# A change to a kernel

A Trainium2 kernel in raw Bass. Each change is traced through the code before it is run; then its result is given, and at the end why.

## The kernel

This version passes the check below. Parts that the changes do not touch are left out, as marked.

~~~python
from contextlib import ExitStack
import numpy as np
import concourse.bass as bass
from concourse import mybir
F32 = mybir.dt.float32
F32R = mybir.dt.float32r
BF16 = mybir.dt.bfloat16
F16 = mybir.dt.float16
ALU = mybir.AluOpType
ACT = mybir.ActivationFunctionType
AX = mybir.AxisListType.X
NB = 8
NT = 16
D = 512
DH = 128
FF = 2048
SCALE = float(1.0 / np.sqrt(128))
TOPK = 54
MAGIC = 1536.0
MASK = -float(2.0 ** 126)
class Lane:
    def __init__(self, eng, name, sem):
        self.e = eng
        self.name = name
        self.sem = sem
        self.n = 0
        self.seen = {}
    def wait(self, *tokens):
        for t in tokens:
            if t is not None and self.seen.get(t[0], 0) < t[2]:
                self.seen[t[0]] = t[2]
                self.e.wait_ge(t[1], t[2])
    def sig(self, ins):
        self.n += 1
        ins.then_inc(self.sem, 1)
        return (self.name, self.sem, self.n)
class Slot:
    def __init__(self, name, sem):
        self.name = name
        self.sem = sem
        self.n = 0
    def go(self, lane, out, in_):
        self.n += 16
        lane.e.dma_start(out, in_).then_inc(self.sem, 16)
        return (self.name, self.sem, self.n)
def block_kernel(nc, a, out):
    with ExitStack() as top:
        sem = lambda n: top.enter_context(nc.semaphore(n))
        V = Lane(nc.vector, "v", sem("s_v"))
        A = Lane(nc.scalar, "a", sem("s_a"))
        G = Lane(nc.gpsimd, "g", sem("s_g"))
        P = Lane(nc.tensor, "p", sem("s_p"))
        S = Lane(nc.sync, "s", sem("s_s"))
        slot = lambda n: Slot(n, sem("d_" + n))
        ot_dram = nc.dram_tensor("ot_scratch", (NT, 4, 128, 2, 512), F32, kind="Internal").ap()
        x2_dram = nc.dram_tensor("x2_scratch", (NT, 128, D), F32, kind="Internal").ap()
        def sb(stack, name, shape, dt):
            return stack.enter_context(nc.sbuf_tensor(name, shape, dt))
        banks = [top.enter_context(nc.psum_tensor(f"bank{i}", [128, 512], F32)) for i in range(4)]
        quad = top.enter_context(nc.psum_tensor("quad", [128, 4, 512], F32))
        idf = sb(top, "idf", [128, 128], F32)
        idb = sb(top, "idb", [128, 128], BF16)
        idh = sb(top, "idh", [128, 128], F16)
# ... lines 64 to 72 left out
        def everyone(*tokens):
            for lane in (V, A, G, P, S):
                lane.wait(*tokens)
        everyone(t_id, t_const)
        def split(raw, hi, lo, ready, hi_on):
            if hi_on == "a":
                A.wait(*ready)
                t = A.sig(nc.scalar.copy(hi, raw))
            else:
                V.wait(*ready)
                t = V.sig(nc.vector.tensor_copy(hi, raw))
            V.wait(t, *ready)
            u = V.sig(nc.vector.tensor_tensor(lo, raw, hi.bitcast(F32), ALU.subtract))
            return t, u
        def rstd_of(var_eps, rs):
            return G.sig(nc.gpsimd.tensor_tensor(rs, var_eps, half[:, 0:var_eps.shape[1]], ALU.pow))
        def attention():
# ... lines 90 to 136 left out
            PT = [sb(st, f"PT{j}", [128, 2, 512], F32R) for j in range(2)]
            OT = [sb(st, f"OT{j}", [128, 512], F32R) for j in range(2)]
# ... lines 139 to 186 left out
            def ln_b(b, t):
                j = 4 * b + 2 + t
                x = stg[:, j % 2, :]
                V.wait(ev["ln rs", j])
                ev["ln", j] = V.sig(nc.vector.tensor_scalar(x, x, mv[:, 2 * t:2 * t + 1], rs[:, t:t + 1],
                                                            ALU.subtract, ALU.mult))
# ... lines 193 to 388 left out
            NBLK = 8 * NB
# ... lines 390 to 464 left out
        def here(*more):
            return [(x.name, x.sem, x.n) for x in (P, V, A, G)] + list(more)
# ... lines 467 to 486 left out
        def quantise(x, amax, col, xh, ready):
            V.wait(*ready)
            V.wait(V.sig(nc.vector.tensor_scalar(col[:, 0:1], amax, 1e-5, None, ALU.max)))
            V.wait(V.sig(nc.vector.reciprocal(col[:, 1:2], col[:, 0:1])))
            V.wait(V.sig(nc.vector.tensor_scalar(col[:, 2:3], col[:, 1:2], 127.0, None, ALU.mult)))
            return V.sig(nc.vector.tensor_scalar(xh, x, col[:, 2:3], MAGIC, ALU.mult, ALU.add))
# ... lines 493 to 497 left out
            gam = sb(st, "gam", [128, 2, 8], F32)
# ... lines 499 to 522 left out
            xn = sb(st, "xn", [128, 512], F32)
            xh = sb(st, "xh", [128, 512], F16)
# ... lines 525 to 527 left out
            hh = sb(st, "hh", [128, 2048], F16)
            hT = sb(st, "hT", [128, 2048], BF16)
            cl = sb(st, "cl", [128, 2, 32], F32)
# ... lines 531 to 536 left out
            def loads(n):
                if n >= NT:
                    return
                S.wait(ev.get(("out", n - 3)))
                ev["x", n] = d_x[n % 3].go(S, xr[:, n % 3, :], a["x"][n])
                for g in range(4):
                    c = 4 * n + g
                    S.wait(ev.get(("y mm", c - 6)))
                    ev["ot", c] = d_ot[c % 6].go(S, ot[:, c % 6].bitcast(F32), ot_dram[n, g])
# ... lines 546 to 609 left out
                ev["hh", n] = V.sig(nc.vector.tensor_scalar(hh[:], vq[:], MAGIC, None, ALU.add))
# ... lines 611 to 623 left out
            def down(n):
                c = cl[:, n % 2, :]
                P.wait(ev["hT", n], ev.get(("x2", n - 1)))
                for k in range(16):
                    m = nc.tensor.matmul(bM[:], hT[:, k * 128:k * 128 + 128], w2[:, k * 512:k * 512 + 512],
                                         start=(k == 0), stop=(k == 15))
                ev["down", n] = P.sig(m)
                V.wait(ev["down", n])
                x = xr[:, n % 3, :]
                ev["x2", n] = V.sig(nc.vector.scalar_tensor_tensor(x, bM[:], c[:, 23:24], x, ALU.mult, ALU.add))
                S.wait(ev["x2", n])
                ev["out", n] = d_o[n % 3].go(S, x2_dram[n], x)
# ... lines 636 to 655 left out
        def layer1(start):
# ... lines 657 to 663 left out
            co = sb(st, "co", [128, 16], F32)
# ... lines 665 to 701 left out
            lnw = sb(st, "lnw", [128, 2048], F32)
            xs = sb(st, "xs", [128, 2, 2, 512], F32)
            x3 = sb(st, "x3", [128, 2, 2, 512], F32)
            cn = sb(st, "cn", [128, 2, 2, 512], F32)
            kT = [sb(st, f"akT{j}", [128, 4, 256], F32R) for j in range(2)]
            vv = [sb(st, f"avv{j}", [128, 2, 512], F32R) for j in range(2)]
            xn = sb(st, "axn", [128, 512], F32)
            xT = [sb(st, f"axT{j}", [128, 4, 256], F32R) for j in range(2)]
            qT = [sb(st, f"aqT{j}", [128, 4, 256], F32R) for j in range(2)]
            oT = qT
            pT = [sb(st, f"apT{j}", [128, 2, 256], F32R) for j in range(2)]
            sc = sb(st, "sc", [128, 2, 256], F32)
            wk = sb(st, "wk", [128, 256], F32)
            pm = sb(st, "pm", [128, 2, 256], F32)
            fn = sb(st, "fn", [128, 512], F32)
            xh = sb(st, "bxh", [128, 512], F16)
            xq = sb(st, "bxq", [128, 512], BF16)
            sg = sb(st, "sg", [128, 2, 512], F32)
            h = sb(st, "bh", [128, 2048], F32)
            hw = sb(st, "bhw", [128, 2048], F32)
            hh = sb(st, "bhh", [128, 2048], F16)
            hT = sb(st, "bhT", [128, 2048], BF16)
            cl = sb(st, "bcl", [128, 2, 2, 64], F32)
# ... lines 725 to 731 left out
            d_x = [slot("l_x0"), slot("l_x1"), slot("l_x2"), slot("l_x3")]
            d_o = [slot("l_o0"), slot("l_o1"), slot("l_o2"), slot("l_o3")]
            ev = {}
            fr = {"bT": None, "A0": None, "A1": None, "bM": None}
            def loads(b):
                for t in range(2):
                    n = 2 * b + t
                    S.wait(ev.get(("x3", n - 4)))
                    ev["x", n] = d_x[n % 4].go(S, xs[:, b % 2, t, :], x2_dram[n])
            def ctx(b):
                for c, (src, dst) in enumerate((("ctxT", kT), ("ctx", vv))):
                    for t in range(2):
                        S.wait(ev.get(("cn free", c, t)))
                        tl = d_c[2 * c + t].go(S, cn[:, c, t, :], a[src][2 * b + t])
                        if c == 0:
                            r = cn[:, 0, t, :].rearrange("p (k n) -> p k n", k=4)
                            d0, d1 = (dst[j][:, :, t * 128:t * 128 + 128] for j in range(2))
                            prior = ev.get(("s done", b - 1))
                        else:
                            r = cn[:, 1, t, :]
                            d0, d1 = (dst[j][:, t, :] for j in range(2))
                            prior = ev.get(("o mm", b - 1))
                        _, u = split(r, d0, d1, [tl, prior], "v")
                        ev["cn free", c, t] = ev["ctx", b] = u
            def stats(n, x, ready, c):
                V.wait(*ready)
                V.wait(V.sig(nc.vector.bn_stats(c[:, 0:6], x)))
                V.wait(V.sig(nc.vector.bn_aggr(c[:, 6:8], c[:, 0:6])))
                G.wait(V.sig(nc.vector.tensor_scalar(c[:, 8:9], c[:, 7:8], 1e-5, None, ALU.add)))
                return rstd_of(c[:, 8:9], c[:, 9:10])
            def xa(b):
                for t in range(2):
                    n = 2 * b + t
                    c = cl[:, b % 2, t, :]
                    x = xs[:, b % 2, t, :]
                    V.wait(stats(n, x, [ev["x", n]], c), ev.get("xn free"))
                    tn = V.sig(nc.vector.tensor_scalar(xn[:], x, c[:, 6:7], c[:, 9:10], ALU.subtract, ALU.mult))
                    P.wait(tn, fr["bT"])
                    for k in range(4):
                        m = nc.tensor.transpose(bT[:, k * 128:k * 128 + 128], xn[:, k * 128:k * 128 + 128], idf[:])
                    tp = P.sig(m)
                    ev["xn free"] = tp
                    s = slice(t * 128, t * 128 + 128)
                    _, u = split(bT[:].rearrange("p (k n) -> p k n", k=4), xT[0][:, :, s], xT[1][:, :, s],
                                 [tp, ev.get(("q mm", b - 1))], "a")
                    fr["bT"] = ev["xT", b] = u
            def xb(b):
                P.wait(ev["xT", b])
                for j in range(2):
                    P.wait(fr[f"A{j}"])
                    for mm in range(2):
                        m0 = (2 * j + mm) * 128
                        n = 0
                        for p, q in ((0, 0), (1, 0), (0, 1)):
                            for k in range(4):
                                m = nc.tensor.matmul(bA[j][:, mm * 256:mm * 256 + 256], wq[p][:, k, m0:m0 + 128],
                                                     xT[q][:, k, :], start=(n == 0), stop=(n == 11))
                                n += 1
                    tp = P.sig(m)
                    d = [qT[i][:, 2 * j:2 * j + 2, :] for i in range(2)]
                    _, u = split(bA[j][:].rearrange("p (m n) -> p m n", m=2), d[0], d[1],
                                 [tp, ev.get(("y mm", 2 * b - 1))], "a")
                    fr[f"A{j}"] = ev["qT", b] = u
                ev["q mm", b] = tp
            def xc(b, t):
                n = 2 * b + t
                c = cl[:, b % 2, t, :]
                P.wait(ev["qT", b], ev["ctx", b], fr[f"A{t}"])
                i = 0
                for p, q in ((0, 0), (1, 0), (0, 1)):
                    for k in range(4):
                        m = nc.tensor.matmul(bA[t][:, 0:256], qT[p][:, k, t * 128:t * 128 + 128], kT[q][:, k, :],
                                             start=(i == 0), stop=(i == 11))
                        i += 1
                tp = P.sig(m)
                ev["s mm", n] = tp
                if t:
                    ev["s done", b] = tp
                s = sc[:, t, :]
                V.wait(tp, ev.get(("exp", n - 2)))
                ts = V.sig(nc.vector.tensor_scalar(s, bA[t][:, 0:256], co[:, 11:12], None, ALU.mult))
                fr[f"A{t}"] = ts
                V.wait(ts)
                V.wait(V.sig(nc.vector.max(c[:, 16:24], s)))
                ts = V.sig(nc.vector.tensor_scalar(s, s, c[:, 16:17], None, ALU.subtract))
                A.wait(ts, ev.get(("pm", n - 2)), ev.get(("p turn", b - 1)))
                te = A.sig(nc.scalar.activation(pm[:, t, :], s, ACT.Exp))
                ev["exp", n] = te
                V.wait(ts)
                src = s
                for r in range(7):
                    V.wait(V.sig(nc.vector.max(c[:, 24:32], src)))
                    if r < 6:
                        V.wait(V.sig(nc.vector.match_replace(wk[:], c[:, 24:32], src, -3.0e38)))
                        src = wk[:]
                thr = c[:, 24 + (TOPK - 49):25 + (TOPK - 49)]
                V.wait(te)
                V.wait(V.sig(nc.vector.scalar_tensor_tensor(pm[:, t, :], s, thr, pm[:, t, :], ALU.is_ge, ALU.mult,
                                                            accum_out=c[:, 32:33])))
                V.wait(V.sig(nc.vector.reciprocal(c[:, 33:34], c[:, 32:33])))
                ev["pm", n] = V.sig(nc.vector.tensor_scalar(pm[:, t, :], pm[:, t, :], c[:, 33:34], None, ALU.mult))
            def xd(b):
                P.wait(ev["pm", 2 * b], ev["pm", 2 * b + 1], fr["bT"])
                for k in range(2):
                    for t in range(2):
                        o = k * 256 + t * 128
                        m = nc.tensor.transpose(bT[:, o:o + 128], pm[:, t, k * 128:k * 128 + 128], idf[:])
                tp = P.sig(m)
                ev["p turn", b] = tp
                _, u = split(bT[:].rearrange("p (k n) -> p k n", k=2), pT[0][:], pT[1][:],
                             [tp, ev.get(("o mm", b - 1))], "a")
                fr["bT"] = ev["pT", b] = u
            def xe(b):
                P.wait(ev["pT", b])
                for j in range(2):
                    P.wait(fr[f"A{j}"])
                    for mm in range(2):
                        m0 = (2 * j + mm) * 128
                        n = 0
                        for p, q in ((0, 0), (1, 0), (0, 1)):
                            for k in range(2):
                                m = nc.tensor.matmul(bA[j][:, mm * 256:mm * 256 + 256], vv[p][:, k, m0:m0 + 128],
                                                     pT[q][:, k, :], start=(n == 0), stop=(n == 5))
                                n += 1
                    tp = P.sig(m)
                    d = [oT[i][:, 2 * j:2 * j + 2, :] for i in range(2)]
                    _, u = split(bA[j][:].rearrange("p (m n) -> p m n", m=2), d[0], d[1], [tp, ev["s done", b]], "a")
                    fr[f"A{j}"] = ev["oT", b] = u
                ev["o mm", b] = tp
            def xf(b, t):
                n = 2 * b + t
                P.wait(ev["oT", b], fr[f"A{t}"])
                i = 0
                for p, q in ((0, 0), (1, 0), (0, 1)):
                    for k in range(4):
                        m = nc.tensor.matmul(bA[t][:], oT[p][:, k, t * 128:t * 128 + 128], wo[q][:, k, :],
                                             start=(i == 0), stop=(i == 11))
                        i += 1
                tp = P.sig(m)
                ev["y mm", n] = tp
                V.wait(tp, ev.get(("out", n - 4)))
                fr[f"A{t}"] = ev["x3", n] = V.sig(nc.vector.tensor_tensor(x3[:, b % 2, t, :], bA[t][:],
                                                                          xs[:, b % 2, t, :], ALU.add))
            def fa(n):
                b, t = divmod(n, 2)
                c = cl[:, b % 2, t, :]
                x = x3[:, b % 2, t, :]
                V.wait(stats(n, x, [ev["x3", n]], c))
                V.wait(V.sig(nc.vector.tensor_scalar(fn[:], x, c[:, 6:7], c[:, 9:10], ALU.subtract, ALU.mult)))
                tm = V.sig(nc.vector.tensor_reduce(c[:, 10:11], fn[:], AX, ALU.max, apply_absolute_value=True))
                tq = quantise(fn[:], c[:, 10:11], c[:, 11:14], xh[:], [tm, ev.get(("xt", n - 1))])
                V.sig(nc.vector.tensor_scalar(c[:, 34:35], c[:, 11:12], 1.0 / 127, gam[:, 0, 0:1], ALU.mult, ALU.mult))
                ev["cg", n] = V.sig(nc.vector.tensor_scalar(c[:, 35:36], c[:, 11:12], 1.0 / 127, gam[:, 1, 0:1],
                                                            ALU.mult, ALU.mult))
                P.wait(tq, fr["bT"])
                bank = bT[:].bitcast(F16)
                for k in range(4):
                    m = nc.tensor.transpose(bank[:, k * 128:k * 128 + 128], xh[:, k * 128:k * 128 + 128], idh[:])
                tp = P.sig(m)
                ev["xt", n] = tp
                A.wait(tp, ev.get(("g mm", n - 1)))
                fr["bT"] = ev["xq", n] = A.sig(nc.scalar.activation(xq[:], bank[:, 0:512], ACT.Copy, bias=-MAGIC))
            def fb(n):
                b, t = divmod(n, 2)
                c = cl[:, b % 2, t, :]
                P.wait(ev["xq", n])
                for j in range(4):
                    u = 2 * (j % 2)
                    P.wait(ev.get(("gu", u)))
                    for w, o in ((wg, 0), (wu, 1)):
                        for k in range(4):
                            m = nc.tensor.matmul(quad[:, u + o, :], xq[:, k * 128:k * 128 + 128],
                                                 w[:, k * 2048 + j * 512:k * 2048 + j * 512 + 512],
                                                 start=(k == 0), stop=(k == 3))
                        tp = P.sig(m)
                        if o == 0:
                            A.wait(tp, ev["cg", n], ev.get(("gu", u)))
                            ta = A.sig(nc.scalar.activation(sg[:, j % 2, :], quad[:, u, :], ACT.Silu,
                                                            scale=c[:, 34:35]))
                    V.wait(tp, ta, ev.get(("ssq", n - 1)), ev.get(("hw", n - 1)))
                    ev["gu", u] = V.sig(nc.vector.scalar_tensor_tensor(h[:, j * 512:j * 512 + 512], quad[:, u + 1, :],
                                                                       c[:, 35:36], sg[:, j % 2, :], ALU.mult,
                                                                       ALU.mult))
                ev["g mm", n] = tp
                G.wait(ev["gu", 2], ev["gu", 0], ev.get(("hh", n - 1)), ev.get(("ssq", n - 1)))
                ev["hw", n] = G.sig(nc.gpsimd.tensor_tensor(hw[:], h[:], lnw[:], ALU.mult))
                A.wait(ev["gu", 2], ev["gu", 0], ev.get(("ht", n - 1)))
                ev["ssq", n] = A.sig(nc.scalar.activation(hh[:], h[:], ACT.Square, accum_out=c[:, 36:37]))
                V.wait(ev["ssq", n])
                V.wait(V.sig(nc.vector.tensor_scalar(c[:, 37:38], c[:, 36:37], 1.0 / 2048, 1e-6, ALU.mult, ALU.add)))
                G.wait((V.name, V.sem, V.n))
                ev["rms", n] = rstd_of(c[:, 37:38], c[:, 38:39])
            def fc(n):
                b, t = divmod(n, 2)
                c = cl[:, b % 2, t, :]
                V.wait(ev["rms", n], ev["hw", n])
                V.wait(V.sig(nc.vector.tensor_reduce(c[:, 39:40], hw[:], AX, ALU.max, apply_absolute_value=True)))
                V.wait(V.sig(nc.vector.tensor_scalar(c[:, 40:41], c[:, 39:40], c[:, 38:39], 1e-5, ALU.mult, ALU.max)))
                V.wait(V.sig(nc.vector.reciprocal(c[:, 41:42], c[:, 40:41])))
                V.sig(nc.vector.tensor_scalar(c[:, 43:44], c[:, 40:41], 1.0 / 127, gam[:, 2, 0:1], ALU.mult, ALU.mult))
                V.wait(V.sig(nc.vector.tensor_scalar(c[:, 42:43], c[:, 41:42], 127.0, c[:, 38:39], ALU.mult, ALU.mult)))
                ev["hh", n] = V.sig(nc.vector.tensor_scalar(hh[:], hw[:], c[:, 42:43], MAGIC, ALU.mult, ALU.add))
            def fd(n):
                b, t = divmod(n, 2)
                c = cl[:, b % 2, t, :]
                P.wait(ev["hh", n])
                bank = bT[:].bitcast(F16)
                for j in range(2):
                    P.wait(fr["bT"])
                    for k in range(8):
                        m = nc.tensor.transpose(bank[:, k * 128:k * 128 + 128],
                                                hh[:, (8 * j + k) * 128:(8 * j + k) * 128 + 128], idh[:])
                    tp = P.sig(m)
                    A.wait(tp, ev.get(("down", n - 1)))
                    fr["bT"] = A.sig(nc.scalar.activation(hT[:, j * 1024:j * 1024 + 1024], bank, ACT.Copy, bias=-MAGIC))
                ev["ht", n] = tp
                P.wait(fr["bT"], fr["bM"])
                for k in range(16):
                    m = nc.tensor.matmul(bM[:], hT[:, k * 128:k * 128 + 128], wd[:, k * 512:k * 512 + 512],
                                         start=(k == 0), stop=(k == 15))
                ev["down", n] = P.sig(m)
                V.wait(ev["down", n])
                x = x3[:, b % 2, t, :]
                fr["bM"] = V.sig(nc.vector.scalar_tensor_tensor(x, bM[:], c[:, 43:44], x, ALU.mult, ALU.add))
                S.wait(fr["bM"])
                ev["out", n] = d_o[n % 4].go(S, out[n], x)
            loads(0)
            for b in range(NB + 1):
                x_ = b < NB
                f_ = b >= 1
                n = 2 * (b - 1)
                if x_:
                    if b + 1 < NB:
                        loads(b + 1)
                    ctx(b)
                    xa(b)
                if f_:
                    fa(n)
                if x_:
                    xb(b)
                if f_:
                    fb(n)
                if x_:
                    xc(b, 0)
                    xc(b, 1)
                if f_:
                    fc(n)
                    fa(n + 1)
                    fd(n)
                    fb(n + 1)
                if x_:
                    xd(b)
                    xe(b)
                if f_:
                    fc(n + 1)
                    fd(n + 1)
                if x_:
                    xf(b, 0)
                    xf(b, 1)
            S.wait(*[ev["out", n] for n in range(NT - 4, NT)])
# ... lines 992 to 998 left out
def kernel(**inputs):
# ... lines 1000 to 1004 left out
    ctx = f["ctx_2048"].reshape(NT, 128, D)
    inv = (1.0 / np.float32(10000.0) ** (np.arange(0, 128, 2, dtype=np.float32) / np.float32(128))).astype(np.float32)
    fr = np.outer(np.arange(256, dtype=np.float32), inv).astype(np.float32)
# ... lines 1008 to 1012 left out
    row = lambda w: np.broadcast_to(w[None], (128, 128))
# ... lines 1014 to 1044 left out
    aps = {k[3:]: nc.dram_tensor(k, v.shape, mybir.dt.from_np(v.dtype), kind="ExternalInput").ap()
           for k, v in arrays.items()}
    out = nc.dram_tensor("out_0", (NT, 128, D), F32, kind="ExternalOutput").ap()
# ... lines 1048 to 1051 left out
~~~

## The check

Each version is built for the chip and then run in the instruction-level simulator with its race detector on. The run must end, and the outputs must be finite and agree with the reference within bounds. A version can fail by a data race, a semaphore race, a deadlock, NaN or inf, wrong values, a read of memory that it has not written, or a refusal by the build. The simulator fills memory that was never written with NaN and refuses most reads of bytes that still belong to an earlier tile. The race detector takes semaphore waits and drains, with what follows from them, as order. Queue order serves between TensorE's matmuls and transposes, except in the row-tile case below; on another engine it does not order a compute instruction's write after an earlier compute instruction's read, whatever the distance. It also counts as data races, when nothing orders them, two engines on one PSUM bank and 32-partition quadrant, reads included; two matmuls from different row tiles of one tiling mode into one bank and quadrant; and two Pool instructions in which different Q7 cores both read or both write the same 16 partitions, the cores being counted from each operand's start partition. A wait on an engine's compute instruction covers its earlier compute instructions. Most reads of SBUF or PSUM bytes last written under another tensor's name are refused, padding included.

## Change 1, to the kernel above

~~~diff
--- before.py
+++ after.py
@@ -700,18 +700,17 @@
                                                  ALU.mult, ALU.mult))
             V.wait(t_co)
             lnw = sb(st, "lnw", [128, 2048], F32)
-            xs = sb(st, "xs", [128, 2, 2, 512], F32)
-            x3 = sb(st, "x3", [128, 2, 2, 512], F32)
+            xs = sb(st, "xs", [128, 5, 2, 512], F32)
             cn = sb(st, "cn", [128, 2, 2, 512], F32)
             kT = [sb(st, f"akT{j}", [128, 4, 256], F32R) for j in range(2)]
             vv = [sb(st, f"avv{j}", [128, 2, 512], F32R) for j in range(2)]
-            xn = sb(st, "axn", [128, 512], F32)
+            xn = sb(st, "axn", [128, 2, 512], F32)
             xT = [sb(st, f"axT{j}", [128, 4, 256], F32R) for j in range(2)]
             qT = [sb(st, f"aqT{j}", [128, 4, 256], F32R) for j in range(2)]
-            oT = qT
+            oT = [sb(st, f"aoT{j}", [128, 4, 256], F32R) for j in range(2)]
             pT = [sb(st, f"apT{j}", [128, 2, 256], F32R) for j in range(2)]
             sc = sb(st, "sc", [128, 2, 256], F32)
-            wk = sb(st, "wk", [128, 256], F32)
+            wk = sb(st, "wk", [128, 2, 256], F32)
             pm = sb(st, "pm", [128, 2, 256], F32)
             fn = sb(st, "fn", [128, 512], F32)
             xh = sb(st, "bxh", [128, 512], F16)
@@ -719,9 +718,10 @@
             sg = sb(st, "sg", [128, 2, 512], F32)
             h = sb(st, "bh", [128, 2048], F32)
             hw = sb(st, "bhw", [128, 2048], F32)
+            junk = sb(st, "junk", [128, 512], BF16)
             hh = sb(st, "bhh", [128, 2048], F16)
             hT = sb(st, "bhT", [128, 2048], BF16)
-            cl = sb(st, "bcl", [128, 2, 2, 64], F32)
+            cl = sb(st, "bcl", [128, 5, 2, 64], F32)
             bA = [banks[0], banks[1]]
             bM, bT = banks[2], banks[3]
             d_l = slot("l_ln")
@@ -729,52 +729,94 @@
             V.wait(t_ln)
             G.wait(t_ln)
             d_c = [slot("l_c0"), slot("l_c1"), slot("l_c2"), slot("l_c3")]
-            d_x = [slot("l_x0"), slot("l_x1"), slot("l_x2"), slot("l_x3")]
-            d_o = [slot("l_o0"), slot("l_o1"), slot("l_o2"), slot("l_o3")]
+            d_x = [slot(f"l_x{j}") for j in range(10)]
+            d_o = [slot(f"l_o{j}") for j in range(10)]
             ev = {}
             fr = {"bT": None, "A0": None, "A1": None, "bM": None}
+            queues = {}
+            def start_q(key, gen):
+                queues[key] = gen
+            def pull(key):
+                if next(queues[key], "end") == "end":
+                    del queues[key]
+            def fill(count):
+                for _ in range(count):
+                    if not queues:
+                        return
+                    key = next(iter(queues))
+                    gen = queues.pop(key)
+                    if next(gen, "end") != "end":
+                        queues[key] = gen
+            def finish(key):
+                while key in queues:
+                    pull(key)
+                    other = [k for k in queues if k != key]
+                    if key in queues and other:
+                        k = other[0]
+                        gen = queues.pop(k)
+                        if next(gen, "end") != "end":
+                            queues[k] = gen
+            def col(n):
+                return cl[:, n // 2 % 5, n % 2, :]
+            def row(n):
+                return xs[:, n // 2 % 5, n % 2, :]
             def loads(b):
+                if b >= NB:
+                    return
                 for t in range(2):
                     n = 2 * b + t
-                    S.wait(ev.get(("x3", n - 4)))
-                    ev["x", n] = d_x[n % 4].go(S, xs[:, b % 2, t, :], x2_dram[n])
-            def ctx(b):
-                for c, (src, dst) in enumerate((("ctxT", kT), ("ctx", vv))):
-                    for t in range(2):
-                        S.wait(ev.get(("cn free", c, t)))
-                        tl = d_c[2 * c + t].go(S, cn[:, c, t, :], a[src][2 * b + t])
-                        if c == 0:
-                            r = cn[:, 0, t, :].rearrange("p (k n) -> p k n", k=4)
-                            d0, d1 = (dst[j][:, :, t * 128:t * 128 + 128] for j in range(2))
-                            prior = ev.get(("s done", b - 1))
-                        else:
-                            r = cn[:, 1, t, :]
-                            d0, d1 = (dst[j][:, t, :] for j in range(2))
-                            prior = ev.get(("o mm", b - 1))
-                        _, u = split(r, d0, d1, [tl, prior], "v")
-                        ev["cn free", c, t] = ev["ctx", b] = u
-            def stats(n, x, ready, c):
+                    S.wait(ev.get(("out", n - 10)))
+                    ev["x", n] = d_x[n % 10].go(S, row(n), x2_dram[n])
+            def ctx(b, c):
+                if b < 0 or b >= NB:
+                    return
+                src, dst = (("ctxT", kT), ("ctx", vv))[c]
+                for t in range(2):
+                    S.wait(ev.get(("cn free", c, t)))
+                    tl = d_c[2 * c + t].go(S, cn[:, c, t, :], a[src][2 * b + t])
+                    if c == 0:
+                        r = cn[:, 0, t, :].rearrange("p (k n) -> p k n", k=4)
+                        d0, d1 = (dst[j][:, :, t * 128:t * 128 + 128] for j in range(2))
+                        prior = ev.get(("s mm", 2 * b - 1))
+                    else:
+                        r = cn[:, 1, t, :]
+                        d0, d1 = (dst[j][:, t, :] for j in range(2))
+                        prior = ev.get(("o mm", b - 1))
+                    A.wait(tl, prior)
+                    th = A.sig(nc.scalar.copy(d0, r))
+                    G.wait(tl, th)
+                    u = G.sig(nc.gpsimd.tensor_tensor(d1, r, d0.bitcast(F32), ALU.subtract))
+                    ev["cn free", c, t] = ev["ctx", b, c] = u
+            def stats(x, ready, c):
                 V.wait(*ready)
-                V.wait(V.sig(nc.vector.bn_stats(c[:, 0:6], x)))
-                V.wait(V.sig(nc.vector.bn_aggr(c[:, 6:8], c[:, 0:6])))
+                t = V.sig(nc.vector.bn_stats(c[:, 0:6], x))
+                yield
+                V.wait(t)
+                t = V.sig(nc.vector.bn_aggr(c[:, 6:8], c[:, 0:6]))
+                yield
+                V.wait(t)
                 G.wait(V.sig(nc.vector.tensor_scalar(c[:, 8:9], c[:, 7:8], 1e-5, None, ALU.add)))
-                return rstd_of(c[:, 8:9], c[:, 9:10])
-            def xa(b):
-                for t in range(2):
-                    n = 2 * b + t
-                    c = cl[:, b % 2, t, :]
-                    x = xs[:, b % 2, t, :]
-                    V.wait(stats(n, x, [ev["x", n]], c), ev.get("xn free"))
-                    tn = V.sig(nc.vector.tensor_scalar(xn[:], x, c[:, 6:7], c[:, 9:10], ALU.subtract, ALU.mult))
-                    P.wait(tn, fr["bT"])
-                    for k in range(4):
-                        m = nc.tensor.transpose(bT[:, k * 128:k * 128 + 128], xn[:, k * 128:k * 128 + 128], idf[:])
-                    tp = P.sig(m)
-                    ev["xn free"] = tp
-                    s = slice(t * 128, t * 128 + 128)
-                    _, u = split(bT[:].rearrange("p (k n) -> p k n", k=4), xT[0][:, :, s], xT[1][:, :, s],
-                                 [tp, ev.get(("q mm", b - 1))], "a")
-                    fr["bT"] = ev["xT", b] = u
+                t = rstd_of(c[:, 8:9], c[:, 9:10])
+                yield
+                V.wait(t)
+            def xa(n):
+                c = col(n)
+                x = row(n)
+                yield from stats(x, [ev["x", n]], c)
+                V.wait(ev.get(("xn free", n - 2)))
+                ev["xn", n] = V.sig(nc.vector.tensor_scalar(xn[:, n % 2, :], x, c[:, 6:7], c[:, 9:10],
+                                                            ALU.subtract, ALU.mult))
+                yield
+            def xa_turn(n):
+                P.wait(ev["xn", n], fr["bT"])
+                for k in range(4):
+                    m = nc.tensor.transpose(bT[:, k * 128:k * 128 + 128], xn[:, n % 2, k * 128:k * 128 + 128], idf[:])
+                tp = P.sig(m)
+                ev["xn free", n] = tp
+                s = slice(n % 2 * 128, n % 2 * 128 + 128)
+                _, u = split(bT[:].rearrange("p (k n) -> p k n", k=4), xT[0][:, :, s], xT[1][:, :, s],
+                             [tp, ev.get(("q mm", n // 2 - 1))], "a")
+                fr["bT"] = ev["xT", n // 2] = u
             def xb(b):
                 P.wait(ev["xT", b])
                 for j in range(2):
@@ -790,46 +832,62 @@
                     tp = P.sig(m)
                     d = [qT[i][:, 2 * j:2 * j + 2, :] for i in range(2)]
                     _, u = split(bA[j][:].rearrange("p (m n) -> p m n", m=2), d[0], d[1],
-                                 [tp, ev.get(("y mm", 2 * b - 1))], "a")
+                                 [tp, ev.get(("s mm", 2 * b - 1))], "a")
                     fr[f"A{j}"] = ev["qT", b] = u
+                    fill(2)
                 ev["q mm", b] = tp
-            def xc(b, t):
-                n = 2 * b + t
-                c = cl[:, b % 2, t, :]
-                P.wait(ev["qT", b], ev["ctx", b], fr[f"A{t}"])
+            def xc(n):
+                b, t = divmod(n, 2)
+                P.wait(ev["qT", b], ev["ctx", b, 0], fr[f"A{t}"])
                 i = 0
                 for p, q in ((0, 0), (1, 0), (0, 1)):
                     for k in range(4):
                         m = nc.tensor.matmul(bA[t][:, 0:256], qT[p][:, k, t * 128:t * 128 + 128], kT[q][:, k, :],
                                              start=(i == 0), stop=(i == 11))
                         i += 1
-                tp = P.sig(m)
-                ev["s mm", n] = tp
-                if t:
-                    ev["s done", b] = tp
+                ev["s mm", n] = P.sig(m)
+                A.wait(ev["s mm", n], ev.get(("pm", n - 2)))
+                fr[f"A{t}"] = ev["sc", n] = A.sig(nc.scalar.activation(sc[:, t, :], bA[t][:, 0:256], ACT.Copy,
+                                                                       scale=co[:, 11:12]))
+            def topk(n):
+                t = n % 2
+                c = col(n)
                 s = sc[:, t, :]
-                V.wait(tp, ev.get(("exp", n - 2)))
-                ts = V.sig(nc.vector.tensor_scalar(s, bA[t][:, 0:256], co[:, 11:12], None, ALU.mult))
-                fr[f"A{t}"] = ts
-                V.wait(ts)
-                V.wait(V.sig(nc.vector.max(c[:, 16:24], s)))
-                ts = V.sig(nc.vector.tensor_scalar(s, s, c[:, 16:17], None, ALU.subtract))
-                A.wait(ts, ev.get(("pm", n - 2)), ev.get(("p turn", b - 1)))
-                te = A.sig(nc.scalar.activation(pm[:, t, :], s, ACT.Exp))
-                ev["exp", n] = te
-                V.wait(ts)
-                src = s
-                for r in range(7):
-                    V.wait(V.sig(nc.vector.max(c[:, 24:32], src)))
-                    if r < 6:
-                        V.wait(V.sig(nc.vector.match_replace(wk[:], c[:, 24:32], src, -3.0e38)))
-                        src = wk[:]
-                thr = c[:, 24 + (TOPK - 49):25 + (TOPK - 49)]
-                V.wait(te)
-                V.wait(V.sig(nc.vector.scalar_tensor_tensor(pm[:, t, :], s, thr, pm[:, t, :], ALU.is_ge, ALU.mult,
-                                                            accum_out=c[:, 32:33])))
-                V.wait(V.sig(nc.vector.reciprocal(c[:, 33:34], c[:, 32:33])))
-                ev["pm", n] = V.sig(nc.vector.tensor_scalar(pm[:, t, :], pm[:, t, :], c[:, 33:34], None, ALU.mult))
+                w = wk[:, t, :]
+                V.wait(ev["sc", n])
+                tm = V.sig(nc.vector.max(c[:, 16:24], s))
+                yield
+                V.wait(tm)
+                tn = V.sig(nc.vector.tensor_scalar(c[:, 32:33], c[:, 16:17], -1.0, None, ALU.mult))
+                A.wait(ev["sc", n], tn, ev.get(("p turn", n // 2 - 1)))
+                ev["exp", n] = A.sig(nc.scalar.activation(pm[:, t, :], s, ACT.Exp, bias=c[:, 32:33]))
+                yield
+                top, src = c[:, 16:24], s
+                for r in range(6):
+                    V.wait(tm)
+                    tm = V.sig(nc.vector.match_replace(w, top, src, -3.0e38))
+                    yield
+                    V.wait(tm)
+                    top, src = c[:, 24:32], w
+                    tm = V.sig(nc.vector.max(top, w))
+                    yield
+                V.wait(tm)
+                k = 24 + (TOPK - 49)
+                tm = V.sig(nc.vector.tensor_scalar(c[:, 33:34], c[:, k:k + 1], c[:, 16:17], None, ALU.subtract))
+                yield
+                V.wait(tm)
+                tm = V.sig(nc.vector.tensor_scalar(w, s, c[:, 16:17], c[:, 33:34], ALU.subtract, ALU.is_ge))
+                yield
+                V.wait(tm, ev["exp", n])
+                tm = V.sig(nc.vector.scalar_tensor_tensor(pm[:, t, :], w, 1.0, pm[:, t, :], ALU.mult, ALU.mult,
+                                                          accum_out=c[:, 34:35]))
+                yield
+                V.wait(tm)
+                tm = V.sig(nc.vector.reciprocal(c[:, 35:36], c[:, 34:35]))
+                yield
+                G.wait(tm)
+                ev["pm", n] = G.sig(nc.gpsimd.tensor_scalar(pm[:, t, :], pm[:, t, :], c[:, 35:36], 1.0,
+                                                            ALU.mult, ALU.mult))
             def xd(b):
                 P.wait(ev["pm", 2 * b], ev["pm", 2 * b + 1], fr["bT"])
                 for k in range(2):
@@ -842,7 +900,7 @@
                              [tp, ev.get(("o mm", b - 1))], "a")
                 fr["bT"] = ev["pT", b] = u
             def xe(b):
-                P.wait(ev["pT", b])
+                P.wait(ev["pT", b], ev["ctx", b, 1])
                 for j in range(2):
                     P.wait(fr[f"A{j}"])
                     for mm in range(2):
@@ -855,11 +913,13 @@
                                 n += 1
                     tp = P.sig(m)
                     d = [oT[i][:, 2 * j:2 * j + 2, :] for i in range(2)]
-                    _, u = split(bA[j][:].rearrange("p (m n) -> p m n", m=2), d[0], d[1], [tp, ev["s done", b]], "a")
+                    _, u = split(bA[j][:].rearrange("p (m n) -> p m n", m=2), d[0], d[1],
+                                 [tp, ev.get(("y mm", 2 * b - 1))], "a")
                     fr[f"A{j}"] = ev["oT", b] = u
+                    fill(1)
                 ev["o mm", b] = tp
-            def xf(b, t):
-                n = 2 * b + t
+            def xf(n):
+                b, t = divmod(n, 2)
                 P.wait(ev["oT", b], fr[f"A{t}"])
                 i = 0
                 for p, q in ((0, 0), (1, 0), (0, 1)):
@@ -869,21 +929,32 @@
                         i += 1
                 tp = P.sig(m)
                 ev["y mm", n] = tp
-                V.wait(tp, ev.get(("out", n - 4)))
-                fr[f"A{t}"] = ev["x3", n] = V.sig(nc.vector.tensor_tensor(x3[:, b % 2, t, :], bA[t][:],
-                                                                          xs[:, b % 2, t, :], ALU.add))
+                V.wait(tp)
+                fr[f"A{t}"] = ev["x3", n] = V.sig(nc.vector.tensor_tensor(row(n), bA[t][:], row(n), ALU.add))
             def fa(n):
-                b, t = divmod(n, 2)
-                c = cl[:, b % 2, t, :]
-                x = x3[:, b % 2, t, :]
-                V.wait(stats(n, x, [ev["x3", n]], c))
-                V.wait(V.sig(nc.vector.tensor_scalar(fn[:], x, c[:, 6:7], c[:, 9:10], ALU.subtract, ALU.mult)))
-                tm = V.sig(nc.vector.tensor_reduce(c[:, 10:11], fn[:], AX, ALU.max, apply_absolute_value=True))
-                tq = quantise(fn[:], c[:, 10:11], c[:, 11:14], xh[:], [tm, ev.get(("xt", n - 1))])
-                V.sig(nc.vector.tensor_scalar(c[:, 34:35], c[:, 11:12], 1.0 / 127, gam[:, 0, 0:1], ALU.mult, ALU.mult))
-                ev["cg", n] = V.sig(nc.vector.tensor_scalar(c[:, 35:36], c[:, 11:12], 1.0 / 127, gam[:, 1, 0:1],
+                c = col(n)
+                x = row(n)
+                yield from stats(x, [ev["x3", n]], c)
+                t = V.sig(nc.vector.tensor_scalar(fn[:], x, c[:, 6:7], c[:, 9:10], ALU.subtract, ALU.mult))
+                yield
+                V.wait(t)
+                t = V.sig(nc.vector.tensor_reduce(c[:, 10:11], fn[:], AX, ALU.max, apply_absolute_value=True))
+                yield
+                V.wait(t)
+                t = V.sig(nc.vector.tensor_scalar(c[:, 11:12], c[:, 10:11], 1e-5, None, ALU.max))
+                yield
+                V.wait(t)
+                t = V.sig(nc.vector.reciprocal(c[:, 12:13], c[:, 11:12]))
+                V.sig(nc.vector.tensor_scalar(c[:, 36:37], c[:, 11:12], 1.0 / 127, gam[:, 0, 0:1], ALU.mult, ALU.mult))
+                ev["cg", n] = V.sig(nc.vector.tensor_scalar(c[:, 37:38], c[:, 11:12], 1.0 / 127, gam[:, 1, 0:1],
                                                             ALU.mult, ALU.mult))
-                P.wait(tq, fr["bT"])
+                V.wait(t)
+                t = V.sig(nc.vector.tensor_scalar(c[:, 13:14], c[:, 12:13], 127.0, None, ALU.mult))
+                yield
+                V.wait(t, ev.get(("xt", n - 1)))
+                ev["xh", n] = V.sig(nc.vector.tensor_scalar(xh[:], fn[:], c[:, 13:14], MAGIC, ALU.mult, ALU.add))
+            def fa_turn(n):
+                P.wait(ev["xh", n], fr["bT"])
                 bank = bT[:].bitcast(F16)
                 for k in range(4):
                     m = nc.tensor.transpose(bank[:, k * 128:k * 128 + 128], xh[:, k * 128:k * 128 + 128], idh[:])
@@ -891,12 +962,14 @@
                 ev["xt", n] = tp
                 A.wait(tp, ev.get(("g mm", n - 1)))
                 fr["bT"] = ev["xq", n] = A.sig(nc.scalar.activation(xq[:], bank[:, 0:512], ACT.Copy, bias=-MAGIC))
-            def fb(n):
-                b, t = divmod(n, 2)
-                c = cl[:, b % 2, t, :]
+            def fb(n, hook, count):
+                c = col(n)
                 P.wait(ev["xq", n])
                 for j in range(4):
+                    if j in hook:
+                        hook[j]()
                     u = 2 * (j % 2)
+                    s = slice(j * 512, j * 512 + 512)
                     P.wait(ev.get(("gu", u)))
                     for w, o in ((wg, 0), (wu, 1)):
                         for k in range(4):
@@ -907,88 +980,146 @@
                         if o == 0:
                             A.wait(tp, ev["cg", n], ev.get(("gu", u)))
                             ta = A.sig(nc.scalar.activation(sg[:, j % 2, :], quad[:, u, :], ACT.Silu,
-                                                            scale=c[:, 34:35]))
-                    V.wait(tp, ta, ev.get(("ssq", n - 1)), ev.get(("hw", n - 1)))
-                    ev["gu", u] = V.sig(nc.vector.scalar_tensor_tensor(h[:, j * 512:j * 512 + 512], quad[:, u + 1, :],
-                                                                       c[:, 35:36], sg[:, j % 2, :], ALU.mult,
-                                                                       ALU.mult))
+                                                            scale=c[:, 36:37]))
+                    V.wait(tp, ta, ev.get(("ssq", n - 1, j)), ev.get(("hw", n - 1, j)))
+                    th = ev["gu", u] = V.sig(nc.vector.scalar_tensor_tensor(h[:, s], quad[:, u + 1, :], c[:, 37:38],
+                                                                            sg[:, j % 2, :], ALU.mult, ALU.mult))
+                    G.wait(th, ev.get(("hh", n - 1)))
+                    ev["hw", n, j] = G.sig(nc.gpsimd.tensor_tensor(hw[:, s], h[:, s], lnw[:, s], ALU.mult))
+                    A.wait(th)
+                    ev["ssq", n, j] = A.sig(nc.scalar.activation(junk[:], h[:, s], ACT.Square,
+                                                                 accum_out=c[:, 44 + j:45 + j]))
+                    fill(count)
+                    if j:
+                        hmax(n, j - 1)
                 ev["g mm", n] = tp
-                G.wait(ev["gu", 2], ev["gu", 0], ev.get(("hh", n - 1)), ev.get(("ssq", n - 1)))
-                ev["hw", n] = G.sig(nc.gpsimd.tensor_tensor(hw[:], h[:], lnw[:], ALU.mult))
-                A.wait(ev["gu", 2], ev["gu", 0], ev.get(("ht", n - 1)))
-                ev["ssq", n] = A.sig(nc.scalar.activation(hh[:], h[:], ACT.Square, accum_out=c[:, 36:37]))
-                V.wait(ev["ssq", n])
-                V.wait(V.sig(nc.vector.tensor_scalar(c[:, 37:38], c[:, 36:37], 1.0 / 2048, 1e-6, ALU.mult, ALU.add)))
-                G.wait((V.name, V.sem, V.n))
-                ev["rms", n] = rstd_of(c[:, 37:38], c[:, 38:39])
+            def hmax(n, j):
+                c = col(n)
+                V.wait(ev["hw", n, j])
+                ev["hmax", n] = V.sig(nc.vector.tensor_reduce(c[:, 40 + j:41 + j], hw[:, j * 512:j * 512 + 512], AX,
+                                                              ALU.max, apply_absolute_value=True))
             def fc(n):
-                b, t = divmod(n, 2)
-                c = cl[:, b % 2, t, :]
-                V.wait(ev["rms", n], ev["hw", n])
-                V.wait(V.sig(nc.vector.tensor_reduce(c[:, 39:40], hw[:], AX, ALU.max, apply_absolute_value=True)))
-                V.wait(V.sig(nc.vector.tensor_scalar(c[:, 40:41], c[:, 39:40], c[:, 38:39], 1e-5, ALU.mult, ALU.max)))
-                V.wait(V.sig(nc.vector.reciprocal(c[:, 41:42], c[:, 40:41])))
-                V.sig(nc.vector.tensor_scalar(c[:, 43:44], c[:, 40:41], 1.0 / 127, gam[:, 2, 0:1], ALU.mult, ALU.mult))
-                V.wait(V.sig(nc.vector.tensor_scalar(c[:, 42:43], c[:, 41:42], 127.0, c[:, 38:39], ALU.mult, ALU.mult)))
-                ev["hh", n] = V.sig(nc.vector.tensor_scalar(hh[:], hw[:], c[:, 42:43], MAGIC, ALU.mult, ALU.add))
-            def fd(n):
-                b, t = divmod(n, 2)
-                c = cl[:, b % 2, t, :]
-                P.wait(ev["hh", n])
+                c = col(n)
+                V.wait(ev["ssq", n, 3])
+                t = V.sig(nc.vector.tensor_reduce(c[:, 48:49], c[:, 44:48], AX, ALU.add))
+                yield
+                V.wait(t)
+                t = V.sig(nc.vector.tensor_scalar(c[:, 49:50], c[:, 48:49], 1.0 / 2048, 1e-6, ALU.mult, ALU.add))
+                G.wait(t)
+                tr = rstd_of(c[:, 49:50], c[:, 50:51])
+                yield
+                hmax(n, 3)
+                yield
+                V.wait(ev["hmax", n])
+                t = V.sig(nc.vector.tensor_reduce(c[:, 51:52], c[:, 40:44], AX, ALU.max))
+                yield
+                V.wait(t, tr)
+                t = V.sig(nc.vector.tensor_scalar(c[:, 52:53], c[:, 51:52], c[:, 50:51], 1e-5, ALU.mult, ALU.max))
+                yield
+                V.wait(t)
+                t = V.sig(nc.vector.reciprocal(c[:, 53:54], c[:, 52:53]))
+                V.sig(nc.vector.tensor_scalar(c[:, 55:56], c[:, 52:53], 1.0 / 127, gam[:, 2, 0:1], ALU.mult, ALU.mult))
+                yield
+                V.wait(t)
+                t = V.sig(nc.vector.tensor_scalar(c[:, 54:55], c[:, 53:54], 127.0, c[:, 50:51], ALU.mult, ALU.mult))
+                A.wait(t, ev["hw", n, 3], ev.get(("ht", n - 1, 1)))
+                for j in range(2):
+                    s = slice(j * 1024, j * 1024 + 1024)
+                    ev["hh", n, j] = ev["hh", n] = A.sig(nc.scalar.activation(hh[:, s], hw[:, s], ACT.Copy,
+                                                                              bias=MAGIC, scale=c[:, 54:55]))
+            def turn(n, j):
+                P.wait(ev["hh", n, j], fr["bT"])
                 bank = bT[:].bitcast(F16)
-                for j in range(2):
-                    P.wait(fr["bT"])
-                    for k in range(8):
-                        m = nc.tensor.transpose(bank[:, k * 128:k * 128 + 128],
-                                                hh[:, (8 * j + k) * 128:(8 * j + k) * 128 + 128], idh[:])
-                    tp = P.sig(m)
-                    A.wait(tp, ev.get(("down", n - 1)))
-                    fr["bT"] = A.sig(nc.scalar.activation(hT[:, j * 1024:j * 1024 + 1024], bank, ACT.Copy, bias=-MAGIC))
-                ev["ht", n] = tp
-                P.wait(fr["bT"], fr["bM"])
+                for k in range(8):
+                    m = nc.tensor.transpose(bank[:, k * 128:k * 128 + 128],
+                                            hh[:, (8 * j + k) * 128:(8 * j + k) * 128 + 128], idh[:])
+                tp = ev["ht", n, j] = P.sig(m)
+                A.wait(tp, ev.get(("down", n - 1)))
+                fr["bT"] = ev["hT", n, j] = A.sig(nc.scalar.activation(hT[:, j * 1024:j * 1024 + 1024], bank,
+                                                                       ACT.Copy, bias=-MAGIC))
+            def down(n):
+                c = col(n)
+                P.wait(ev["hT", n, 0], ev["hT", n, 1], fr["bM"])
                 for k in range(16):
                     m = nc.tensor.matmul(bM[:], hT[:, k * 128:k * 128 + 128], wd[:, k * 512:k * 512 + 512],
                                          start=(k == 0), stop=(k == 15))
                 ev["down", n] = P.sig(m)
                 V.wait(ev["down", n])
-                x = x3[:, b % 2, t, :]
-                fr["bM"] = V.sig(nc.vector.scalar_tensor_tensor(x, bM[:], c[:, 43:44], x, ALU.mult, ALU.add))
+                x = row(n)
+                fr["bM"] = V.sig(nc.vector.scalar_tensor_tensor(x, bM[:], c[:, 55:56], x, ALU.mult, ALU.add))
                 S.wait(fr["bM"])
-                ev["out", n] = d_o[n % 4].go(S, out[n], x)
+                ev["out", n] = d_o[n % 10].go(S, out[n], x)
             loads(0)
-            for b in range(NB + 1):
-                x_ = b < NB
-                f_ = b >= 1
-                n = 2 * (b - 1)
+            loads(1)
+            ctx(0, 0)
+            for t in range(2):
+                start_q(("xa", t), xa(t))
+            for t in range(2):
+                finish(("xa", t))
+                xa_turn(t)
+            for s in range(NB + 3):
+                x_, o_, f_ = s < NB, 1 <= s <= NB, 2 <= s <= NB + 1
+                o = s - 1
+                n = 2 * (s - 2)
+                m1 = n - 1
+                g_ = 0 <= m1 < NT
+                if f_:
+                    fb(n, {2: lambda: turn(m1, 0), 3: lambda: turn(m1, 1)} if g_ else {}, 3)
+                elif g_:
+                    turn(m1, 0)
+                    turn(m1, 1)
+                if g_:
+                    down(m1)
+                loads(s + 2)
+                if f_:
+                    start_q(("fa", n + 1), fa(n + 1))
+                    start_q(("fc", n), fc(n))
+                if o_:
+                    finish(("tk", 2 * o))
+                    finish(("tk", 2 * o + 1))
+                    xd(o)
                 if x_:
-                    if b + 1 < NB:
-                        loads(b + 1)
-                    ctx(b)
-                    xa(b)
+                    xb(s)
                 if f_:
-                    fa(n)
+                    finish(("fc", n))
+                    finish(("fa", n + 1))
+                    fa_turn(n + 1)
+                if o_:
+                    xe(o)
+                ctx(s, 1)
+                if s + 1 < NB:
+                    for t in range(2):
+                        start_q(("xa", 2 * s + 2 + t), xa(2 * s + 2 + t))
                 if x_:
-                    xb(b)
+                    xc(2 * s)
+                    fill(2)
+                    xc(2 * s + 1)
+                    start_q(("tk", 2 * s), topk(2 * s))
+                    start_q(("tk", 2 * s + 1), topk(2 * s + 1))
+                if o_:
+                    xf(2 * o)
+                if s + 1 < NB:
+                    finish(("xa", 2 * s + 2))
+                    xa_turn(2 * s + 2)
+                if o_:
+                    xf(2 * o + 1)
+                if s + 1 < NB:
+                    finish(("xa", 2 * s + 3))
+                    xa_turn(2 * s + 3)
+                if o_:
+                    start_q(("fa", 2 * o), fa(2 * o))
                 if f_:
-                    fb(n)
-                if x_:
-                    xc(b, 0)
-                    xc(b, 1)
+                    fb(n + 1, {2: lambda: turn(n, 0), 3: lambda: turn(n, 1)}, 3)
+                    down(n)
+                    start_q(("fc", n + 1), fc(n + 1))
+                ctx(s + 1, 0)
+                if o_:
+                    finish(("fa", 2 * o))
+                    fa_turn(2 * o)
                 if f_:
-                    fc(n)
-                    fa(n + 1)
-                    fd(n)
-                    fb(n + 1)
-                if x_:
-                    xd(b)
-                    xe(b)
-                if f_:
-                    fc(n + 1)
-                    fd(n + 1)
-                if x_:
-                    xf(b, 0)
-                    xf(b, 1)
-            S.wait(*[ev["out", n] for n in range(NT - 4, NT)])
+                    finish(("fc", n + 1))
+            assert not queues
+            S.wait(*[ev["out", n] for n in range(NT)])
             st.close()
         t = attention()
         ones = sb(top, "ones", [128, 128], F32)
~~~

### Trace

1. The diff in order.
- Tiles: `xs` goes to 5 block slots and `x3` goes. `xn`, `wk` double, `oT` gets its own bytes, `junk` is new, `cl` goes to 5 slots.
- Slots: `d_x`, `d_o` go from 4 to 10 each.
- New generator queues: `start_q`, `pull`, `fill`, `finish`.
- `ctx` is split by operand and moved to ACT and Pool. `stats`, `xa`, `topk`, `fa`, `fc` become generators. `xa_turn`, `fa_turn`, `turn`, `down` are split out.
- `xb` now waits on `s mm`, and `oT` waits on `y mm`. `xc` copies scores with ACT. Exp takes `bias=c[:, 32:33]`. `fb` works in four column chunks with hooks.
- The stage loop is three deep, s = 0..10.

2. Space, bytes per partition.
- Growth: xs+x3 16384 to 20480 (+4096), xn +2048, oT +8192, wk +1024, junk +1024, cl +1536, which is 17920.
- Printed layer-1 tiles: lnw 8192, xs 20480, cn 8192, kT 8192, vv 8192, xn 4096, xT 8192, qT 8192, oT 8192, pT 4096, sc+wk+pm+fn 8192, xh+xq 2048, sg 4096, h+hw 16384, junk 1024, hh+hT 8192, cl 2560. The sum is 128512.
- Weights as indexed: wq and wo two parts each of 8192 (32768); wg, wu, wd 16384 each if BF16 (49152). Running total 210432.
- idf, idb, idh 1024 and co 64 give 211520. The Trainium skill puts about 208 KiB (about 212,800) within use and `ones` takes 512 more, so about 800 remain for `half`, `gam` and the left-out lines. Those lines are not printed. What is printed fits, narrowly.

3. Can the queues produce a cycle? Every token comes from `sig` or `go` on an instruction already emitted, so each wait points backwards in one emission order. No cycle forms. The real danger is `ev.get` returning None because the producer is emitted later, or a KeyError.

4. Stage order, by hand.
- s=0: `xb(0)`, `ctx(0,1)`, `xc(0)`, `xc(1)`, then xa(2), xa(3), `ctx(1,0)`. `ev["ctx", 0, 0]` came before the loop.
- s=1: topk 0 and 1 finish, then xd(0), xb(1), xe(0) with `ev["ctx", 0, 1]` from s=0, xc(2), xf(0), xf(1), fa(0).
- s=2: n=0, m1=-1, so `fb(0, {}, 3)`; fa(1) reads `x3` 1 from s=1; fc(0); fb(1) with turn(0); down(0); fc(1).
- s=5: n=6, m1=5, and fc(5) ended at the close of s=4.
- s=9: n=14, fa(15), fb(15). s=10: turn(15,0), turn(15,1), down(15).
- All queues are drained by then, so `assert not queues` holds. The lambdas run inside their own stage.

5. Is an `xs` slot reloaded too early? `loads(s+2)` at s=3 loads n=10, 11 and waits for `out` 0, 1. down(0) was in s=2 and down(1) precedes the load in s=3. At s=5, n=14, 15 need out 4, 5; down(5) is m1. Both tokens exist. Slots 0 to 5 of `d_o` reach 32, each after S waited on 16; slots 6 to 9 are used once. No count is ambiguous.

6. In-place residual: `row(n)` is written by V in xf after V waits for the y matmul, whose chain runs through xT and `xn`, later than every xa read of that row. A wait on an engine's compute instruction covers its earlier compute instructions, so this is ordered.

7. `qT` and `oT`: xb(s) waits `s mm` 2s-1, emitted in stage s-1 and the last reader of qT. xe(o) waits `y mm` 2o-1, the last reader of oT. The removed `s done` wait served only the alias.

8. `ctx`: A waits DMA and `prior`; G waits A. kT: `s mm` 2s+1 precedes ctx(s+1,0). vv: xe(o) precedes ctx(s,1). The next cn DMA waits u, which follows both readers, so `d_c` is safe too.

9. Top-k: ranks 1-8 come first, then six replace/max rounds, the last giving 49-56. TOPK 54 is index 5, column 29. Both sides of `is_ge` are value minus c16, rounded alike, so ties with the threshold hold. Every round is preceded by `V.wait(tm)`. `wk` and columns are separate for the two interleaved runs.
- `sc` reuse: A waits `pm` n-2, and finish of tk precedes xc. `pm` reuse: Exp waits `p turn` of the block before, emitted in xd(o) earlier.

10. `junk` is written by ACT each chunk without a direct self-wait. The next write waits `th`, whose V instruction waited `ta`, an ACT instruction behind the previous Square. That orders write after write, also from chunk 3 to the next tile's chunk 0.

11. hw, h, hh, hT: h waits `ssq` and `hw` of n-1, chunk j. hw waits `hh` n-1, where ACT waited V past all four hmax reads. hh waits `ht` n-1 chunk 1, emitted by the hook at j=3 before fc's tail. hT waits down n-1: down(m1) is before turn(n), and down(n-1) of the earlier stage before turn(m1).

12. Columns: c37 is read by V with no direct wait, but `ta` follows A's wait on `cg`. c55 is older than the c54 write that ACT waited for before hh, so down sees it. hmax 0, 1, 2 in fb and 3 in fc fill 40 to 43; ssq fills 44 to 47, read after `ssq` 3. xa's stats columns 0 to 9 are reused by fa on the same tile, but each write follows a V or G wait newer than the old reads.

13. PSUM: bT passes through `fr["bT"]` in every turn, hooks included; after split, V's token follows ACT's read. bA[t] goes from ACT's copy to xf by `fr`, and xf to xb likewise. In quad, `gu` covers V's bank and, through `ta`, ACT's. bM uses `fr["bM"]`. No two engines meet on a bank.

14. Operands: Pool touches only SBUF (cn, kT, vv, pm, h, lnw, hw, `cl` and `half`). ACT Copy with a pointer scale and immediate bias fits scale*in+bias. fp16 output at 1536 still rounds to integers. `accum_out` is fp32. Whether memory under the shifted tiles is released by earlier staging depends on unseen lines of `layer1`; nothing printed shows a fault.

15. Weighing: no printed line gives a race, cycle or wrong value. The riskiest new access is the in-place `xs` slot, closed by `S.wait(ev.get(("out", n - 10)))` with down(m1) emitted before `loads(s + 2)`. The leftover risk is the SBUF total, with about 0.8 KiB to spare before unseen small tiles. The forecast is a pass.

Verdict before the run: it passes the check (chance of passing: 77 in 100).

### Result

The version passed the check.

## Why change 1 passed

A near version failed with a data race:

~~~text
RaceCondition: Single-core race (core 0)
READ(xs) without proper synchronization with prior op WRITE(xs) that updates d_l_x1 to 32, but this READ only waited on d_l_x1 >= 16. The prior op is SDMA packets on HWDGE queue of SP (qSPDynamicHW) engines 0,1,2,3,4,5,6,7,8,9,10,11,12,13,14,15 (#311 on engine 0).
Prior Instruction I-17993 :  SP DMACopy out=[dt.float32@xs_set+512:[[5120, 128], [1, 512]]] in=[dt.float32@x2_scratch_set+720896:[[512, 128], [1, 512]]] queue=qSPDynamicHW mode=Copy oob_is_err=True cce_op=AluOpType.bypass single_packet=False ant_dge_precooked=True  update:S[d_l_x1]+=16
[cut]
~~~

From that version to this one:

~~~diff
--- before.py
+++ after.py
@@ -1059,5 +1059,4 @@
                 xa_turn(t)
             for s in range(NB + 3):
-                loads(s + 2)
                 x_, o_, f_ = s < NB, 1 <= s <= NB, 2 <= s <= NB + 1
                 o = s - 1
@@ -1072,4 +1071,5 @@
                 if g_:
                     down(m1)
+                loads(s + 2)
                 if f_:
                     start_q(("fa", n + 1), fa(n + 1))
~~~

The place most easily broken is the reuse of an `xs` row. `loads` guards it with `S.wait(ev.get(("out", n - 10)))`, and `ev.get` returns None, hence no wait, if that token is not yet recorded when the call is made.

At s = 3, `loads(5)` handles n = 10 and 11. It needs `out` 0, from `down(0)` in s = 2, and `out` 1, from `down(m1)` with m1 = 1 in s = 3. Here `loads(s + 2)` stands after `down(m1)`, so both tokens exist and S waits for each.

The near version called `loads(s + 2)` at the top of the stage. There `out` 1 was missing, so tile 11 was loaded with no wait for tile 1's last use.

The message fits. The source offset 720896 is 11 × 65536, the target `xs`+512 is row 1 (block 5 % 5 = 0, t = 1), and `d_l_x1` reaches 32 because 11 % 10 = 1. A read of that row had waited only for 16. The part of the message shown, which is cut, names no reader. It is likely `scalar_tensor_tensor` in `down(1)`.

The deciding rule comes from the code: a wait exists only if its token was recorded first. The message confirms it.

On a chip. No chip run of this version is shown, and a pass in the simulator leaves that open.

The trace in hindsight. The forecast was right. Step 5 decided it: it found that `down(1)` precedes the load in s = 3 and that both `out` tokens exist. Step 15 named the same access and line as the riskiest.

Step 11 has an index slip: "down(n-1) of the earlier stage before turn(m1)". With n = 2(s - 2) and m1 = n - 1, `turn(m1)` waits on `down(n-2)`, which is the one from the earlier stage. `down(n-1)` is `down(m1)` itself and comes after `turn(m1)`. The ordering conclusion still holds.

Step 2's total rested on unprinted weight shapes and types, and step 14 left the release of earlier memory open. The pass settles both doubts for the build and simulator.

To carry over. When a slot's reuse is guarded by a token looked up with `ev.get`, find the first trip on which the slot repeats and check that the call recording the token is emitted before the lookup. Do this for every tile of the block, since here tile 10 was safe in either place and tile 11 was not.
